# A change to a kernel

A Trainium2 kernel in raw Bass. Each change is traced through the code before it is run; then its result is given, and at the end why.

## The inputs

From the reference program:

~~~python
kernel_name = 'mk_metaformer_d1_conv_nchw512_r4_4e329b'
~~~

The reference program's inputs, by name, type and shape:

~~~text
x: float32 [4, 128, 32, 32]
L0_conv_w_scale1: float32 [32, 128, 1, 1]
L0_conv_gn1_g: float32 [32]
L0_conv_gn1_b: float32 [32]
L0_conv_w_cata: float32 [9, 32, 3, 3]
L0_conv_w_catb: float32 [9, 32, 3, 3]
L0_conv_w_catc: float32 [9, 32, 3, 3]
L0_conv_w_catd: float32 [9, 32, 3, 3]
L0_conv_w_scale2: float32 [32, 160, 1, 1]
L0_conv_gn2_g: float32 [32]
L0_conv_gn2_b: float32 [32]
L0_conv_w_scale3: float32 [128, 32, 1, 1]
L0_conv_gn3_g: float32 [128]
L0_conv_gn3_b: float32 [128]
L0_ffn_gate_w: float32 [8, 128]
L0_ffn_w1: float32 [8, 512, 128]
L0_ffn_b1: float32 [8, 512]
L0_ffn_w2: float32 [8, 128, 512]
L0_ffn_b2: float32 [8, 128]
~~~

## The kernel

This version passes the check below. Parts that the changes do not touch are left out, as marked.

~~~python
from contextlib import ExitStack
import concourse.bass as bass
import numpy as np
from concourse import mybir
from concourse.alu_op_type import AluOpType as ALU
ACT = mybir.ActivationFunctionType
F32 = mybir.dt.float32
F16 = mybir.dt.float16
I32 = mybir.dt.int32
U32 = mybir.dt.uint32
AX_X = mybir.AxisListType.X
P = 128
B, C, HH, WW = 4, 128, 32, 32
HW = HH * WW
T = B * HW
CI = 32
KK = 9
DILS = (1, 4, 8, 12)
ND = len(DILS)
HALF = HW // 2
RH = HH // 2
PT = HW // P
TT = T // P
E, HID = 8, 512
HC = HID // P
NQ = 2 * TT
STEP = 2 * P
NJ = (2 * T + E * (STEP - 1)) // STEP
HT = TT // 2
KA = -(-(T - E * (STEP - 1)) // STEP)
QA = KA * STEP // P
LN_C_EPS, GN_EPS, LN_T_EPS = 1e-6, 1e-5, 1e-5
WHOLE = 1.5 * 2.0 ** 23
# ... lines 34 to 38 left out
COLS = {}
def _cols():
    at = 0
# ... lines 42 to 53 left out
def shape_constants():
    c32 = np.zeros((P, NS - COLS["ident"][0]), np.float32)
    base = COLS["ident"][0]
    def put(name, value, rows=P):
# ... lines 58 to 84 left out
def build(nc, x, small, c16, experts, out):
    ctx = ExitStack()
    with ctx:
        def sb(name, shape, dt=F32):
            return ctx.enter_context(nc.sbuf_tensor(name, shape, dt))
        def sem(name):
            return ctx.enter_context(nc.semaphore(name))
        X = sb("X", [P, T])
# ... lines 93 to 110 left out
        aff = sb("aff", [P, 16])
        FE = sb("FE", [P, 2, PT * B * KK])
        mx = sb("mx", [P, ND, PT * B])
        FHL = sb("FHL", [P, ND, PT * B * KK, 2], F16)
        FT = sb("FT", [P, ND, HW], F16)
        PRF = sb("PRF", [P, 8 * HW + STEP])
# ... lines 117 to 121 left out
        XN_AT = 2 * TT * C - TT * NROW
        XN = SCR[:, XN_AT:2 * TT * C].rearrange("p (t n) -> p t n", n=NROW)
# ... lines 124 to 128 left out
        TOKEN_BANK = (5, 2, 3)
        OHN, RUN = 16, 4
        NRUN = OHN // RUN
        OHR = sb("OHR", [P, 2 * TT * P], F16)[:, :].rearrange("p (m i r n) -> p m i r n", i=NRUN, r=P, n=RUN)
        QB = NQ - QA
        OHQ_A_RAW = WCB[:, :, :, :].rearrange("p a b c -> p (a b c)")[:, 0:2 * TT * QA].rearrange(
            "p (m v i q n) -> p m v i q n", v=2, i=NRUN, q=QA, n=RUN)
        OHQ_A = OHQ_A_RAW[:, :, 0]
        ohq_at = B * HW
        raw_at = ohq_at + TT * QB
        OHQ_B = PRF[:, ohq_at:raw_at].bitcast(F16).rearrange("p (m i q n) -> p m i q n", i=NRUN, q=QB, n=RUN)
        def one_hot_q(buffer, m):
            if buffer is OHQ_A:
                return OHQ_A_RAW[:, m, 1, :, :, :]
            n = OHN * QB // 2
            raw = PRF[:, raw_at + m * n:raw_at + (m + 1) * n] if m < 3 else Z[:, 0:n]
            return raw.bitcast(F16).rearrange("p (i q n) -> p i q n", i=NRUN, n=RUN)
        WIDE = RX[:, TT * (C + E):TT * (C + E) + P * RUN // 2].bitcast(F16)
        IOTA_R = WIDE[:, 0:P * RUN].rearrange("p (r n) -> p r n", n=RUN)
        YIN = SCR[:, 0:2 * TT * C].rearrange("p (t j c) -> p t j c", j=2, c=C)
        CMB = MV[:, 0:2, :].rearrange("p s (i n) -> p s i n", n=C)
        OUT = PR[:, 0:B, :]
        st3 = sb("st3", [P, B, 2, 6])
        mv3 = sb("mv3", [P, 10, B])
        st4 = sb("st4", [P, TT, 6])
        ts = sb("ts", [P, 4, TT])
        gw = sb("gw", [P, 9, TT])
        rN, nb = gw[:, 0, :], ts[:, 3, :]
# ... lines 157 to 162 stand in the diff
        slot = sb("slot", [P, 2 * TT])
        q16, r16 = sb("q16", [P, 2 * TT], F16), sb("r16", [P, 2 * TT], F16)
        NL = NJ - KA
        ge = FHL[:, :, :, :].rearrange("p d g v -> p (d g v)").bitcast(F32)[:, 0:4 * NL * E].rearrange(
            "p (v n) -> p v n", v=4)
        at = sb("at", [P, 4, NJ])
        ati = sb("ati", [P, 2, NJ], I32)
        dsti = sb("dsti", [P, 2, NQ], I32)
        FEW = FE[:, :, :].rearrange("p v n -> p (v n)")
        odd, row_gate = FEW[:, 0:NQ], FEW[:, NQ:2 * NQ]
        oddi = FEW[:, 2 * NQ:3 * NQ].bitcast(I32)
        NR = 8
        NWE = 4
        GX = RX[:, 0:NR * NROW].rearrange("p (r n) -> p r n", r=NR)
        YS = RX[:, NR * NROW:NR * (NROW + C)].rearrange("p (r n) -> p r n", r=NR)
        WE = sb("WE", [P, NWE, NWX])
        XTA, YTA = SCR, PRF
        GF = MV[:, 2:4, :]
        PS = ctx.enter_context(nc.psum_tensor("PS", [P, 8, 512], F32))
# ... lines 182 to 184 left out
        def prm_(name):
            a, b = COLS[name]
            return prm[:, a:b]
# ... lines 188 to 199 left out
        def seen(t, d, k, part_):
            oy, ox = DILS[d] * (k // 3 - 1), DILS[d] * (k % 3 - 1)
            a, b, c, e = part_
# ... lines 203 to 245 left out
        zeros_done, si_done = sem("zeros_done"), sem("si_done")
        qr_done, ohr_done, ohq_done = sem("qr_done"), sem("ohr_done"), sem("ohq_done")
        dest_done, steps_done, pad_done = sem("dest_done"), sem("steps_done"), sem("pad_done")
        first_steps_done = sem("first_steps_done")
        gather_ready = sem("gather_ready")
        g_in = [sem(f"g_in{j}") for j in range(8)]
        y_out = [sem(f"y_out{j}") for j in range(8)]
        xt_done, xtc_done, h_done, gelu_done = sem("xt_done"), sem("xtc_done"), sem("h_done"), sem("gelu_done")
        y_done, yt_done, to_done, ys_done = sem("y_done"), sem("yt_done"), sem("to_done"), sem("ys_done")
# ... lines 255 to 261 stand in the diff
        PLAN = ('SsDssEsss', 'SsDssEsss', 'SsDssEsss', 'SPsPsDsPE')
        TAP = 3 * ((4, 3, 1, 5, 7, 0, 2, 6, 8),) + ((4, 3, 5, 7, 2, 1, 6, 8, 0),)
        LOGIT_TAP = (4, 3, 5, 1, 7, 0, 2, 6, 8)
        CENTRE = KK // 2
        NPR = ND * KK
        PIECES = [(n, part_) for n in range(NPR) for part_ in pieces(n // KK, TAP[n // KK][n % KK])]
# ... lines 268 to 300 left out
                    ACCUMULATE.append((BEGIN[n] + h + (14 if d < ND - 1 else 4), d, "S", h))
        ACCUMULATE.sort(key=lambda a: a[0])
        def accumulated(d, what):
            return 2 + [a[1:] for a in ACCUMULATE].index((d, what, 1))
# ... lines 305 to 311 stand in the diff
        RANKS_AFTER = 2
        ONE_HOTS_AT = {4: (0, 1, 2, 3)}
        def complete(m):
            def with_rests(k):
                whole = NQ // 2 - k
                return STEP * min(m, whole) + STEP * k // E * min(max(m - whole, 0), E)
            return min(with_rests(k) for k in range(E))
        SURE = NQ // 2 - (E - 1)
        def width(j):
            return min(STEP, STEP // E * (NJ - j))
        LAST_WRITE = [min(m for m in range(NJ + 1) if complete(m) >= STEP * (k + 1)) for k in range(NPAIR)]
        def turned_out_by(j):
            begun = (j + 8) // 2 if j < NPAIR - 3 else (NPAIR + 4) // 2 + 3 * (j - NPAIR + 4) // 2
            return min(begun, sum(1 for m in LAST_WRITE if m <= j - OLAG))
        def turned_by(j):
            if j < 0:
                return 1
            return min(NPAIR, j + 3) if j > KA - 3 else min(KA, j + 3)
# ... lines 330 to 332 left out
        def first_layer(j, c):
            at = (c % 2) * STEP
            return PS[:, 2 + 2 * (j % 2) + c // 2, at:at + width(j)]
        IN, OUT_T = PS[:, 0, 0:STEP], PS[:, 1, 0:STEP]
        def second_layer(j):
            return PS[:, 6 if j < KA else 6 + j % 2, 0:width(j)]
        def step_columns(engine, j):
            if j < SURE:
                return slice(j * STEP, (j + 1) * STEP)
            return bass.ds(column(engine, j), width(j))
        def column(engine, j):
            return nc.values_load(ati[0:1, 1, j:j + 1], engines=(engine,), min_val=0, max_val=2 * T,
                                  skip_runtime_bounds_check_because="a step begins at a slot of its expert")
        def load_outputs(engine, b, h):
            t0 = b * PT + h * PT // 2
            engine.dma_start(YIN[:, t0:t0 + PT // 2, :, :].rearrange("p t c n -> p (t c n)"),
                             yr.rearrange("(a p t) n -> a p (t n)", a=2, p=P)[t0 // HT][
                                 :, 2 * (t0 % HT) * C:2 * (t0 % HT + PT // 2) * C]
                             ).then_inc(y_in[2 * b + h], 16)
        block = ctx.enter_context(nc.Block())
        @block.sync
        def _(sp):
            sp.dma_start(prm[:, :], small).then_inc(small_in, 16)
            for b in (1, 3):
                sp.dma_start(X[:, b * HW:(b + 1) * HW], x[b]).then_inc(x_in[b], 16)
            def store_first_rows(b, a, e):
                sp.wait_ge(xn_done, PT * b + e)
                sp.wait_ge(gates_done, 1)
                sp.dma_start(xra.rearrange("(p t) n -> p t n", t=HT)[:, b * PT + a:b * PT + e, :],
                             XN[:, b * PT + a:b * PT + e, :]).then_inc(first_rows_out[b], 16)
            def store_rows(b):
                sp.wait_ge(xn_done, PT * (b + 1))
                sp.wait_ge(gates_done, b // 2 + 1)
                sp.dma_start(xr.rearrange("(a p t) n -> a p t n", a=2, p=P)[b // 2][:, b % 2 * PT:(b % 2 + 1) * PT, :],
                             XN[:, b * PT:(b + 1) * PT, :]).then_inc(rows_out[b], 16)
            def take_expert(j):
                if j == KA:
                    sp.wait_ge(steps_done, 2)
                if j >= NWE:
                    sp.wait_ge(yt_done, j - NWE + 1)
                e = nc.values_load(ati[0:1, 0, j:j + 1], engines=(mybir.EngineType.SP,), min_val=0, max_val=E - 1,
                                   skip_runtime_bounds_check_because="a count of experts passed, or an expert's number")
                sp.dma_start(WE[:, j % NWE, :], experts[:, bass.ds(e, 1), :].rearrange("p e n -> p (e n)")
# ... lines 376 to 380 left out
            sp.wait_ge(first_steps_done, 1)
            take_expert(0)
            store_rows(1)
            for j in range(1, NWE):
                sp.wait_ge(g_in[2 * j - 1], 16)
                take_expert(j)
            for b in range(B // 2, B):
                store_rows(b)
# ... lines 389 to 398 stand in the diff
                    sp.dma_start(out[b][:, h * HALF:(h + 1) * HALF],
                                 OUT[:, b, h * HALF:(h + 1) * HALF]).then_inc(out_done[b], 16)
            for b in range(B):
                sp.wait_ge(out_done[b], 32)
        @block.gpsimd
        def _(pool):
            for t in (WCB, W2B):
                ap = t[:, :, :] if len(t.shape) == 3 else t[:, :, :, :].rearrange("p a b c -> p a (b c)")
                nc.gpsimd.memset(ap, 0.0).then_inc(zero_done, 1)
            for d in range(ND):
                for n in range(d * KK, (d + 1) * KK):
                    if PLAN[d][n % KK] == "s":
# ... lines 411 to 414 left out
                        total = region(d, k)(SUM2[:, d % 2, :])
                        nc.gpsimd.tensor_tensor(total, total, compact(product_buffer(n), d, k), ALU.add).then_inc(ring_used, 1)
            steps = [0]
            def chain(ins):
                steps[0] += 1
                ins.then_inc(pool_step, 1)
                pool.wait_ge(pool_step, steps[0])
            def token_variance():
                s = slice(0, HT)
                me, ve, mo, vo = (st4[:, s, k] for k in (1, 2, 4, 5))
                pool.wait_ge(tstat_done, B // 2)
                chain(nc.gpsimd.tensor_tensor(ts[:, 0, s], me, mo, ALU.subtract))
# ... lines 427 to 437 left out
            nc.gpsimd.tensor_copy(IOTA_R, k16_("iota").unsqueeze(2).to_broadcast([P, P, RUN])).then_inc(wide_done, 1)
            token_variance()
            s = slice(0, HT)
            pool.wait_ge(mask_done, 1)
            chain(nc.gpsimd.tensor_tensor(gw[:, 2, s], gw[:, 5, s], gw[:, 1, s], ALU.subtract))
# ... lines 443 to 448 left out
            def gather(q):
                if q >= NR and q % 2 == 0:
                    pool.wait_ge(row_gate_done, (q - NR) // 2 + 1)
                    pool.sem_inc(pool_held, 1)
                nc.gpsimd.indirect_dma_start(GX[:, q % NR, :], None, xra if q < QA else xr, bass.IndirectOffsetOnAxis(
                    ap=dsti[:, 0, q:q + 1].bitcast(U32), axis=0)).then_inc(g_in[q % NR], 16)
            def scatter(q):
# ... lines 456 to 458 left out
                nc.gpsimd.indirect_dma_start(yr, bass.IndirectOffsetOnAxis(ap=dsti[:, 1, q:q + 1].bitcast(U32), axis=0),
                                             YS[:, q % NR, :], None).then_inc(y_out[q % NR], 16)
            pool.wait_ge(gather_ready, 1)
            pool.sem_inc(pool_held, 1)
            for q in range(QA):
# ... lines 464 to 467 left out
            for q in range(QA - ALONE, 2 * FIRST_SCATTERS):
# ... lines 469 to 472 left out
            pool.sem_inc(pool_held, 1)
            for q in range(QA, NQ):
                gather(q)
                if (q - QA) % 2 == 1:
# ... lines 477 to 485 stand in the diff
        @block.scalar
        def _(act):
            steps = [0]
# ... lines 489 to 527 left out
            def exponential(d):
# ... lines 529 to 531 left out
                nc.scalar.activation(FHL[:, d, :, 0], FE[:, d % 2, :], ACT.Copy).then_inc(fhi_done, 1)
# ... lines 533 to 602 left out
            pairs = [range(PT // 4), range(PT // 4, PT // 2)]
# ... lines 604 to 612 left out
            def turned(k):
                act.wait_ge(xt_done, k + 1)
                nc.scalar.activation(XTA[:, k * STEP:(k + 1) * STEP], IN, ACT.Copy).then_inc(xtc_done, 1)
                act.wait_ge(odd_done, 1 if k < KA else 2)
                for q in (2 * k, 2 * k + 1):
                    row = GX[:, q % NR, :]
# ... lines 619 to 621 left out
            def gelu(j):
                act.wait_ge(w_in[j % NWE], 16 * (j // NWE + 1))
                act.wait_ge(h_done, j + 1)
                for c in range(HC):
                    last = nc.scalar.activation(GF[:, j % 2, c * STEP:c * STEP + width(j)], first_layer(j, c),
                                                ACT.Gelu, bias=part(j, "b1")[:, c:c + 1])
                last.then_inc(gelu_done, 1)
            def finish(j):
                act.wait_ge(y_done, j + 1)
                if j == HT * P // STEP:
                    act.wait_ge(late_sums_done, 1)
                nc.scalar.activation(YTA[:, j * STEP:(j + 1) * STEP], second_layer(j), ACT.Identity,
# ... lines 634 to 644 left out
            for j in range(NJ):
                gelu(j)
                if 1 <= j <= KA:
# ... lines 648 to 650 left out
                for k in range(max(2, turned_by(j - 1)), turned_by(j)):
                    if k == XN_AT // STEP:
                        for b in range(B):
                            act.wait_ge(rows_out[b], 16)
                    turned(k)
                for b, tiles in NORMS_AT.get(j, ()):
                    token_norm(b, tiles)
                if j == 0:
# ... lines 659 to 666 stand in the diff
            def chain(ins):
                steps[0] += 1
                ins.then_inc(dve_step, 1)
                dve.wait_ge(dve_step, steps[0])
            nc.vector.memset(XTA[:, 2 * T:2 * T + STEP], 0.0).then_inc(pad_done, 1)
            dve.wait_ge(small_in, 16)
            a, g = COLS["w1"][0], COLS["gate"][0]
            nc.vector.tensor_copy(RG[:, 0:P], prm_("ident"))
            dve.wait_ge(wmean_done, 1)
            nc.vector.tensor_tensor(WC1[:, :], prm_("w1"), bank(7, CI), ALU.subtract).then_inc(wc_ready, 1)
            nc.vector.tensor_tensor(RG[:, P:P + E], prm_("gate"), PS[:, 7, CI:CI + E], ALU.subtract).then_inc(wc_ready, 1)
            chain(nc.vector.tensor_scalar(WCS[:, 0, :], prm_("wcat"), SW, None, ALU.mult))
            chain(nc.vector.scalar_tensor_tensor(WCS[:, 1, :], prm_("wcat"), SW, WCS[:, 0, :], ALU.mult, ALU.subtract))
            dve.wait_ge(zero_done, 2)
            for b in range(B):
# ... lines 682 to 686 left out
                w2 = prm_("w2").rearrange("p (s o) -> p s o", s=5)
# ... lines 688 to 690 left out
            for h in range(2):
# ... lines 692 to 694 left out
                nc.vector.scalar_tensor_tensor(VAR[:, s], bank(4 + h), LN_C_EPS, MSQ[:, s], ALU.add,
                                               ALU.subtract).then_inc(var_done, 1)
# ... lines 697 to 702 left out
            gn = prm_("gn")
# ... lines 704 to 708 left out
            chain(nc.vector.tensor_tensor(aff[:, 5:6], gn[:, 1:2], aff[:, 5:6], ALU.subtract))
            nc.vector.tensor_scalar(aff[:, 6:8], aff[:, 4:6], SX, None, ALU.mult).then_inc(gaff_done, 1)
            for n, (a, b) in enumerate(ROWS_OF):
# ... lines 712 to 714 left out
                for i in range(2):
# ... lines 716 to 718 left out
                    nc.vector.scalar_tensor_tensor(XP[i][(LO[i],) + inner], XD[r], SX, XP[i][r], ALU.mult,
                                                   ALU.subtract).then_inc(xl_done, 1)
            def softmax(d, step):
# ... lines 722 to 724 left out
                if step == 0:
                    dve.wait_ge(tlog_done, d + 1)
                    nc.vector.tensor_reduce(m, tl, AX_X, ALU.max).then_inc(fmax_done, 1)
                if step == 1:
                    dve.wait_ge(fmax_done, d + 1)
                    nc.vector.tensor_tensor(fe, tl, wide, ALU.subtract).then_inc(fsub_done, 1)
                if step == 2:
                    dve.wait_ge(fexp_done, d + 1)
                    nc.vector.tensor_reduce(m, fe, AX_X, ALU.add).then_inc(fsum_done, 1)
# ... lines 734 to 739 left out
                if step == 5:
                    dve.wait_ge(fhi_done, d + 1)
                    nc.vector.tensor_tensor(FHL[:, d, :, 1], FE[:, d % 2, :], FHL[:, d, :, 0], ALU.subtract).then_inc(fhl_done, 1)
            for step in range(6):
                softmax(0, step)
            for n in range(NPR):
# ... lines 746 to 757 left out
                for g in range(BEGIN[n], BEGIN[n + 1]):
# ... lines 759 to 762 left out
                    size = (b - a) * (e - c)
                    dve.wait_ge(fb_done, g + 1)
                    nc.vector.tensor_tensor(plane(buffer[:, done:done + size], e - c), seen(XD, d, tap, PIECES[g][1]),
                                            plane(bank(FB_BANK[g % 3], size), e - c), ALU.mult).then_inc(prod_done, 1)
                    done += size
                if kind == "E":
                    dve.wait_ge(prod_done, BEGIN[n + 1])
                    (a, b, c, e), (top, _, _, _) = reach(d, tap), reach(d, SUMMED)
                    total = plane(SUM1[:, d % 2, :])[:, a - top:b - top, c:e]
                    nc.vector.tensor_tensor(total, total, compact(OWN, d, tap), ALU.add).then_inc(own_used, 1)
# ... lines 773 to 780 left out
            nc.vector.tensor_tensor(aff[:, 5:6], gn[:, 3:4], aff[:, 5:6], ALU.subtract).then_inc(gn2a_done, 1)
# ... lines 782 to 797 left out
            nc.vector.scalar_tensor_tensor(m[:, 4, :], m[:, 3, :], GN_EPS, m[:, 4, :], ALU.add,
                                           ALU.subtract).then_inc(gn3v_done, 1)
# ... lines 800 to 818 left out
            L, eq, code, oh1, oh2 = (te(g8[:, k, :]) for k in range(5))
            flat8 = g8.rearrange("p k n -> p (k n)")
            zeros, sl = g8[:, 5, :], g8[:, 0, :]
            before = flat8[:, 6 * E * TT:7 * E * TT + 1]
            def choose(a, b):
                n = b - a
                i8 = prm_("iota8").unsqueeze(1).to_broadcast([P, n, E])
                def wide(v):
                    return v[:, a:b].unsqueeze(2).to_broadcast([P, n, E])
                def largest(L, top, first, onehot):
                    chain(nc.vector.tensor_reduce(top[:, a:b], L, AX_X, ALU.max))
                    chain(nc.vector.tensor_tensor(eq[:, a:b, :], L, wide(top), ALU.is_equal))
                    chain(nc.vector.scalar_tensor_tensor(code[:, a:b, :], eq[:, a:b, :], -float(E), i8, ALU.mult, ALU.add))
                    chain(nc.vector.tensor_reduce(first[:, a:b], code[:, a:b, :], AX_X, ALU.min))
                    chain(nc.vector.tensor_tensor(onehot[:, a:b, :], code[:, a:b, :], wide(first), ALU.is_equal))
                dve.wait_ge(tokc_done, b // 2)
                raw = XTL[:, a:b, C:C + E]
# ... lines 836 to 843 stand in the diff
            by_t = lambda v: v.rearrange("p (e t) -> p t e", e=E)
            first_half = lambda v: v.rearrange("p (c t) -> p c t", c=2)[:, :, 0:HT]
            over = g8[:, 1, :]
            def mark(a, b):
                nc.vector.tensor_tensor(by_t(mask16[:, :])[:, a:b, :], oh1[:, a:b, :], oh2[:, a:b, :],
                                        ALU.add).then_inc(mask_done, 1)
            def place(a, b, places, view):
                shape = [P, 2, b - a, E]
                both, coded = (g8[:, k:k + 2, :].rearrange("p c (t e) -> p c t e", e=E)[:, :, a:b, :] for k in (3, 1))
                tile_of = si[:, 0, :].bitcast(F32)
                chain(nc.vector.tensor_tensor(coded, both, by_t(places).unsqueeze(1).to_broadcast(shape), ALU.mult))
                chain(nc.vector.tensor_reduce(slot.rearrange("p (c t) -> p c t", c=2)[:, :, a:b], coded, AX_X, ALU.add))
                chain(nc.vector.tensor_scalar(view(tile_of), view(slot[:, :]), 1.0 / P, 0.5 / P - 0.5, ALU.mult, ALU.add))
                chain(nc.vector.tensor_scalar(view(q16[:, :]), view(tile_of), WHOLE, -WHOLE, ALU.add, ALU.add))
                chain(nc.vector.scalar_tensor_tensor(view(r16[:, :]), view(q16[:, :]), -float(P), view(slot[:, :]), ALU.mult,
                                                     ALU.add))
            def one_hots(ready, buffer, i, m, lo, n):
                s = slice(m * OHN, (m + 1) * OHN)
                def wide(v, k):
                    return v.rearrange("p (i n) -> p i n", n=RUN).unsqueeze(2).to_broadcast([P, NRUN, k, RUN])
                def each(v, k):
                    return v.unsqueeze(1).to_broadcast([P, NRUN, k, RUN])
                nc.vector.tensor_tensor(one_hot_q(buffer, i), each(IOTA_R[:, lo:lo + n, :], n), wide(q16[:, s], n),
                                        ALU.is_equal).then_inc(oh_done, 1)
                nc.vector.tensor_tensor(OHR[:, m, :, :, :], each(IOTA_R, P), wide(r16[:, s], P), ALU.is_equal).then_inc(ohr_done, 1)
# ... lines 869 to 871 left out
            def destinations(half, b, lo, n):
                dve.wait_ge(dest_done, half)
                bits = bank(b, n).bitcast(I32)
                nc.vector.tensor_scalar(dsti[:, 0, lo:lo + n], bits, 14, T - 1, ALU.arith_shift_right,
                                        ALU.bitwise_and).then_inc(gather_ready, 1)
                nc.vector.tensor_scalar(dsti[:, 1, lo:lo + n], bits, 13, 2 * T - 1, ALU.arith_shift_right,
                                        ALU.bitwise_and).then_inc(scatter_ready, 1)
                dve.wait_ge(scatter_ready, half)
                chain(nc.vector.tensor_scalar(oddi[:, lo:lo + n], dsti[:, 1, lo:lo + n], 1, None, ALU.bitwise_and))
# ... lines 881 to 890 stand in the diff
            begin, ends = by_e(counted[:, :-1])[:, :, 0], by_e(counted[:, 1:])[:, :, HT - 1]
            places = sl[:, 0:n]
            chain(nc.vector.tensor_tensor(size, ends, begin, ALU.subtract))
            chain(nc.vector.tensor_scalar(part_, size, 1.0 / STEP, 0.5 / STEP - 0.5, ALU.mult, ALU.add))
            chain(nc.vector.tensor_scalar(full, part_, WHOLE, -WHOLE, ALU.add, ALU.add))
            chain(nc.vector.tensor_scalar(limit, full, float(STEP), None, ALU.mult))
            chain(nc.vector.tensor_tensor_scan(upto, full, full, 0.0, ALU.add, ALU.max))
            chain(nc.vector.scalar_tensor_tensor(base, upto, float(STEP), limit, ALU.mult, ALU.subtract))
            chain(nc.vector.tensor_tensor(edge, begin, limit, ALU.add))
            chain(nc.vector.tensor_tensor(shift, base, begin, ALU.subtract))
            chain(nc.vector.tensor_tensor(places, counted[:, :-1], PS[:, 1, 0:n], ALU.add))
            chain(nc.vector.tensor_tensor(by_e(over[:, 0:n]), by_e(places), edge.unsqueeze(2).to_broadcast([P, E, HT]), ALU.is_ge))
            chain(nc.vector.scalar_tensor_tensor(places, over[:, 0:n], float(4 * T), places, ALU.mult, ALU.add))
            chain(nc.vector.tensor_tensor(by_e(places), by_e(places), shift.unsqueeze(2).to_broadcast([P, E, HT]), ALU.add))
            place(0, HT, places, first_half)
            dve.wait_ge(wide_done, 1)
            for i in range(2):
                one_hots(i + 1, OHQ_A, i, 2 * i, 0, QA)
            passed = ge[:, 0, 0:KA * E].rearrange("p (q e) -> p q e", e=E)
            chain(nc.vector.tensor_tensor(passed, prm_("count")[:, 0:KA].unsqueeze(2).to_broadcast([P, KA, E]),
                                          upto.unsqueeze(1).to_broadcast([P, KA, E]), ALU.is_gt))
            chain(nc.vector.tensor_reduce(at[:, 1, 0:KA], passed, AX_X, ALU.add))
            nc.vector.tensor_copy(ati[:, 0, 0:KA], at[:, 1, 0:KA]).then_inc(first_steps_done, 1)
            destinations(1, 4, 0, QA)
            token_stats(2)
            token_stats(3)
            s = slice(HT, TT)
            me, ve, mo, vo = (st4[:, s, k] for k in (1, 2, 4, 5))
            dve.wait_ge(tstat_done, B)
            chain(nc.vector.tensor_tensor(ts[:, 0, s], me, mo, ALU.subtract))
# ... lines 921 to 927 left out
            choose(HT, TT)
            mark(HT, TT)
            chain(nc.vector.tensor_tensor(gw[:, 2, s], gw[:, 5, s], gw[:, 1, s], ALU.subtract))
            nc.vector.tensor_tensor(gw[:, 2, s], gw[:, 2, s], rN[:, s], ALU.mult).then_inc(gscale_done, 1)
# ... lines 932 to 990 stand in the diff
                nc.vector.tensor_tensor(X[:, s], X[:, s], R3[:, b, :], ALU.add).then_inc(late_sums_done, 1)
            dve.wait_ge(late_sums_done, 2)
            def finish(j):
# ... lines 994 to 997 left out
                nc.vector.tensor_scalar(YTA[:, step_columns(mybir.EngineType.DVE, j)], second_layer(j), part(j, "b2"), None,
                                        ALU.add).then_inc(yt_done, 1)
            def turned_out(k):
                s = 2 * k % NR
                dve.wait_ge(to_done, k + 1)
                dve.wait_ge(row_gate_done, k + 1)
                if 2 * k >= NR:
                    for r in (s, s + 1):
                        dve.wait_ge(y_out[r], 16 * (2 * k // NR))
# ... lines 1007 to 1011 left out
            dve.wait_ge(steps_done, 2)
            for j in range(NJ + OLAG):
# ... lines 1014 to 1017 left out
                if j - OLAG >= KA:
# ... lines 1019 to 1022 left out
            for k in range(turned_out_by(NJ + OLAG - 1), NPAIR):
                turned_out(k)
            def residual(n):
                b, h = divmod(n, 2)
                dve.wait_ge(ot_done, n + 1)
                nc.vector.tensor_tensor(OUT[:, b, h * HALF:(h + 1) * HALF], bank(2 * (b % 2) + h),
                                        X[:, b * HW + h * HALF:b * HW + (h + 1) * HALF], ALU.add).then_inc(fin_done, 1)
            for n in range(2 * B):
# ... lines 1031 to 1037 stand in the diff
                if n >= 1:
                    residual(n - 1)
            residual(2 * B - 1)
        @block.tensor
        def _(pe):
            pe.wait_ge(small_in, 16)
            nc.tensor.matmul(bank(7, CI + E), prm_("avg"), prm[:, COLS["w1"][0]:COLS["gate"][1]],
# ... lines 1045 to 1053 left out
            per_image(0, prm_("avg")[:, 0:CI], X, mean_done, lambda b: pe.wait_ge(x_in[b], 16))
            per_image(4, prm_("avg")[:, 0:CI], XSQ, msq_done, lambda b: pe.wait_ge(xsq_done, b + 1))
            pe.wait_ge(wc_ready, 1)
            per_image(2, WC1[:, :], X, u_done)
            def keep_busy(n, b):
                for _ in range(n):
                    nc.tensor.matmul(bank(b), k16_("ident"), k16_("sel")[:, 0:HALF], start=True, stop=True)
            def logits(d, tap):
# ... lines 1062 to 1064 left out
                for h in range(2):
                    part_ = a, b, c, e = reach(d, k, h * RH, (h + 1) * RH)
                    for i, t in enumerate(XP):
                        last = nc.tensor.matmul(plane(PS[i * (P // 2):(i + 1) * (P // 2), h, :])[:, a - h * RH:b - h * RH, c:e],
                                                WCB[:, k, d, :],
                                                seen(t, d, k, part_), start=(tap == 0), stop=(tap == KK - 1))
                if tap == KK - 1:
                    last.then_inc(logit_done, 1)
            def turn_logits(d, i):
# ... lines 1074 to 1077 left out
                last = nc.tensor.matmul(PS[:, 5, i * B * KK:(i + 1) * B * KK], LOG[:, d % 2, i * P:(i + 1) * P],
                                        prm_("fold"), start=True, stop=True)
# ... lines 1080 to 1122 left out
            for h in range(2):
                for tap, k in enumerate(LOGIT_TAP):
                    part_ = a, b, c, e = reach(0, k, h * RH, (h + 1) * RH)
# ... lines 1126 to 1143 left out
            for g in range(ACCUMULATE[-1][0] + 1):
# ... lines 1145 to 1149 left out
                d, at = divmod(g, 2 * KK)
# ... lines 1151 to 1162 left out
            def tokens(b, groups=range(PT // 2)):
                for g in (b * PT // 2 + i for i in groups):
# ... lines 1165 to 1172 left out
                    for i in range(2):
                        t = 2 * g + i
                        to = PS[:, TOKEN_BANK[g % 3], i * (C + E):(i + 1) * (C + E)]
                        last = nc.tensor.matmul(to, X[:, t * P:(t + 1) * P], RG[:, :], start=True, stop=(b < B // 2))
                        if b >= B // 2:
                            last = nc.tensor.matmul(to, R3[:, b, t % PT * P:(t % PT + 1) * P], RG[:, :], start=False, stop=True)
# ... lines 1179 to 1185 left out
            keep_busy(3, 5)
            pe.wait_ge(gs_done, 1)
            nc.tensor.matmul(bank(4, 2 * B), prm_("group"), mv3[:, 0:2, :], start=True, stop=True).then_inc(gm_done, 1)
            keep_busy(6, 5)
# ... lines 1190 to 1194 left out
            def first_ranks():
                half = mask16[:, :].rearrange("p (e t) -> p e t", e=E)[:, :, 0:HT]
                pe.wait_ge(mask_done, 1)
                nc.tensor.matmul(bank(1, E * HT), k16_("before"), half, start=True, stop=True)
                nc.tensor.matmul(PS[:, 1, E * HT:2 * E * HT], k16_("ones"), half, start=True, stop=True).then_inc(rank_done, 1)
# ... lines 1200 to 1204 left out
            def one_hot(ready, buffer, i, m, out_, first, last_):
                for done in (ohr_done, ohq_done):
                    pe.wait_ge(done, ready)
                for n in range(OHN):
                    last = nc.tensor.matmul(out_, OHR[:, m, n // RUN, :, n % RUN], buffer[:, i, n // RUN, :, n % RUN],
# ... lines 1210 to 1218 stand in the diff
                nc.tensor.matmul(PS[:, 7, E * TT:2 * E * TT], k16_("ones"), mask16[:, :], start=True, stop=True).then_inc(rank_done, 1)
            def turn_in(k):
                if k >= 1:
                    pe.wait_ge(xtc_done, k)
                for i in range(2):
                    q = 2 * k + i
                    pe.wait_ge(g_in[q % NR], 16 * (q // NR + 1))
                    last = nc.tensor.transpose(IN[:, i * P:(i + 1) * P], GX[:, q % NR, 0:C], prm_("ident"))
                last.then_inc(xt_done, 1)
            def hidden(j):
                pe.wait_ge(w_in[j % NWE], 16 * (j // NWE + 1))
                pe.wait_ge(xtc_done, min(j + 1, NPAIR))
                columns = XTA[:, step_columns(mybir.EngineType.PE, j)]
# ... lines 1232 to 1235 left out
            def output(j):
                pe.wait_ge(gelu_done, j + 1)
                if j == KA:
                    pe.wait_ge(scatter_ready, 2)
                if j >= 1:
                    pe.wait_ge(yt_done, j if j < KA else j - 1)
                for c in range(HC):
                    last = nc.tensor.matmul(second_layer(j), part(j, "w2")[:, c * C:(c + 1) * C],
                                            GF[:, j % 2, c * STEP:c * STEP + width(j)], start=(c == 0), stop=(c == HC - 1))
                last.then_inc(y_done, 1)
            def turn_out(k):
# ... lines 1247 to 1249 left out
                for i in range(2):
                    q = 2 * k + i
                    last = nc.tensor.transpose(OUT_T[:, i * P:(i + 1) * P], YTA[:, q * P:(q + 1) * P], prm_("ident"))
# ... lines 1253 to 1256 left out
            for j in range(NJ + OLAG):
                if j == KA:
                    pe.wait_ge(steps_done, 2)
                if j < NJ:
# ... lines 1261 to 1268 left out
                for m in ONE_HOTS_AT.get(j, ()):
                    one_hot(2 + m + 1, OHQ_B, m, m, bank(7, QB), m == 0, m == 3)
                if j < NJ:
                    for k in range(turned_by(j - 1), turned_by(j)):
                        turn_in(k)
                        if k == RANKS_AFTER:
# ... lines 1275 to 1289 stand in the diff
def kernel(**inputs):
    import concourse.bacc as _bacc
    from concourse.bass_utils import run_bass_kernel_spmd as _run
    a = {k.replace("L0_", ""): np.asarray(v) for k, v in inputs.items()}
# ... lines 1294 to 1315 left out
    aps = {k: nc.dram_tensor(k, v.shape, mybir.dt.from_np(v.dtype), kind="ExternalInput").ap() for k, v in arrays.items()}
# ... lines 1317 to 1320 left out
~~~

## The check

Each version is built for the chip and then run in the instruction-level simulator with its race detector on. The run must end, and the outputs must be finite and agree with the reference within bounds. A version can fail by a data race, a semaphore race, a deadlock, NaN or inf, wrong values, a read of memory that it has not written, or a refusal by the build. The simulator fills memory that was never written with NaN and refuses most reads of bytes that still belong to an earlier tile.

## Change 1, to the kernel above

~~~diff
--- before.py
+++ after.py
@@ -157,6 +157,12 @@
         g8 = FT[:, :, :].rearrange("p d n -> p (d n)").bitcast(F32).rearrange("p (k n) -> p k n", k=8)
         mask16 = sb("mask16", [P, E * TT], F16)
         e8 = sb("e8", [P, 22, E])
+        LATE = (HT, 3 * PT)
+        NPH = len(LATE) + 1
+        counted_to = sb("counted_to", [P, NPH - 1, E])
+        by_phase = sb("by_phase", [P, 4 * (NPH + 1), E])
+        passed_by = sb("passed_by", [P, 4, 2 * E])
+        needed = sb("needed", [P, 2 * E], I32)
         ahead = sb("ahead", [P, 2, E * E])
         e8i = sb("e8i", [P, 2, E], I32)
         si = sb("si", [P, 3, 2 * TT], I32)
@@ -255,7 +261,7 @@
         y_in = [sem(f"y_in{i}") for i in range(2 * B)]
         comb_done, ot_done, fin_done = sem("comb_done"), sem("ot_done"), sem("fin_done")
         gates_done, odd_done, row_gate_done = sem("gates_done"), sem("odd_done"), sem("row_gate_done")
-        comb4_done = sem("comb4_done")
+        comb4_done, needed_done = sem("comb4_done"), sem("needed_done")
         dve_step, pool_step = sem("dve_step"), sem("pool_step")
         out_done = [sem(f"out_done{b}") for b in range(B)]
         pool_held = sem("pool_held")
@@ -305,7 +311,7 @@
         NPAIR = NQ // 2
         OLAG = 1
         FIRST_OUT = 4
-        TAIL_FILL = 40
+        TAIL_FILL = 8
         FIRST_SCATTERS = 3
         ALONE = 7 * NR // 4
         NORMS_AT = {0: ((2, range(2, 6)),), 1: ((2, range(6, PT)), (3, range(2))), 2: ((3, range(2, PT)),)}
@@ -389,10 +395,20 @@
                 take_expert(NWE + b - B // 2)
             for j in range(NWE + B // 2, NJ):
                 take_expert(j)
+            sp.wait_ge(needed_done, 1)
+            for k, images in enumerate(((0, 1), (2,))):
+                for g in range(NR // 2):
+                    landed = nc.values_load(needed[0:1, 4 * k + g:4 * k + g + 1], engines=(mybir.EngineType.SP,), min_val=16,
+                                            max_val=16 * NQ // NR,
+                                            skip_runtime_bounds_check_because="16 times a count of pairs, of which there are 16 to 32")
+                    for j in (2 * g, 2 * g + 1):
+                        sp.wait_ge(y_out[j], landed)
+                for b in images:
+                    for h in range(2):
+                        load_outputs(sp, b, h)
             for j in range(NR):
                 sp.wait_ge(y_out[j], 16 * ((NQ - 1 - j) // NR + 1))
-            for b in range(B):
-                load_outputs(sp, b, 0)
+            load_outputs(sp, B - 1, 0)
             for b in range(B):
                 for h in range(2):
                     sp.wait_ge(fin_done, 2 * b + h + 1)
@@ -477,9 +493,8 @@
                     scatter(2 * FIRST_SCATTERS + (q - QA) // 2)
             for q in range(2 * FIRST_SCATTERS + (NQ - QA) // 2, NQ):
                 scatter(q)
-            for n in range(2 * B):
-                if n >= 4:
-                    pool.wait_ge(ot_done, n - 3)
+            for n in range(2 * B - 2, 2 * B):
+                pool.wait_ge(ot_done, n - 3)
                 t, i = (n + 1) * PT // 2 - 1, (n % 2 + 1) * PT // 2 - 1
                 pool.wait_ge(y_in[n], 16)
                 nc.gpsimd.tensor_tensor(CMB[:, n // 2 % 2, i, :], YIN[:, t, 0, :], YIN[:, t, 1, :], ALU.add).then_inc(comb4_done, 1)
@@ -659,8 +674,7 @@
                     later_gates()
             for j in range(NR):
                 act.wait_ge(y_out[j], 16 * ((NQ - 1 - j) // NR + 1))
-            for b in range(B):
-                load_outputs(act, b, 1)
+            load_outputs(act, B - 1, 1)
         @block.vector
         def _(dve):
             steps = [0]
@@ -836,8 +850,10 @@
                 largest(raw, gw[:, 1, :], gw[:, 6, :], oh1)
                 chain(nc.vector.scalar_tensor_tensor(L[:, a:b, :], oh1[:, a:b, :], -1e30, raw, ALU.mult, ALU.add))
                 largest(L[:, a:b, :], gw[:, 5, :], gw[:, 6, :], oh2)
-            (size, full, limit, upto, base, edge, shift, part_, rest, key, first, start, move, nst, nfirst, tend, short,
-             total, rem, edge2, move2) = (e8[:, k, :] for k in range(21))
+            (size, full, limit, base, edge, shift, part_, rest, key, first, short, total, rem) = (e8[:, k, :] for k in range(13))
+            steps_to, ended, began, edges = (by_phase[:, k * (NPH + 1):(k + 1) * (NPH + 1), :] for k in range(4))
+            upto, nst = ended[:, 0, :], steps_to[:, NPH, :]
+            wholes, start = ended[:, NPH, E - 1:E], began[:, NPH, :]
             larger, held = (ahead[:, k, :].rearrange("p (e f) -> p e f", e=E) for k in range(2))
             per_other = lambda v: v.unsqueeze(1).to_broadcast([P, E, E])
             by_e = lambda v: v.rearrange("p (e t) -> p e t", e=E)
@@ -881,10 +897,11 @@
                 nc.vector.tensor_copy(odd[:, lo:lo + n], oddi[:, lo:lo + n]).then_inc(odd_done, 1)
             nc.vector.memset(zeros, 0.0).then_inc(zeros_done, 1)
             nc.vector.memset(before[:, 0:1], 0.0).then_inc(zeros_done, 1)
+            nc.vector.memset(steps_to[:, 0, :], 0.0).then_inc(zeros_done, 1)
             choose(0, HT)
             mark(0, HT)
             dve.wait_ge(rank_done, 1)
-            dve.wait_ge(zeros_done, 2)
+            dve.wait_ge(zeros_done, 3)
             n = E * HT
             counted = before[:, 0:n + 1]
             chain(nc.vector.tensor_tensor_scan(counted[:, 1:], PS[:, 1, n:2 * n], zeros[:, 0:n], 0.0, ALU.add, ALU.max))
@@ -932,59 +949,90 @@
             dve.wait_ge(rank_done, 2)
             n = E * TT
             chain(nc.vector.tensor_tensor_scan(before[:, 1:], PS[:, 7, n:2 * n], zeros, 0.0, ALU.add, ALU.max))
-            begin, ends = by_e(before[:, :-1])[:, :, 0], by_e(before[:, 1:])[:, :, TT - 1]
-            chain(nc.vector.tensor_tensor(size, ends, begin, ALU.subtract))
+            begin, end = by_e(before[:, :-1])[:, :, 0], by_e(before[:, 1:])[:, :, TT - 1]
+            per_phase = lambda v, n: v.unsqueeze(1).to_broadcast([P, n, E])
+            flat = lambda v: v.rearrange("p k e -> p (k e)")
+            chain(nc.vector.tensor_tensor(size, end, begin, ALU.subtract))
             chain(nc.vector.tensor_tensor(rest, size, limit, ALU.subtract))
+            chain(nc.vector.tensor_tensor(edge, begin, limit, ALU.add))
+            for k, t in enumerate(LATE):
+                chain(nc.vector.tensor_tensor(counted_to[:, k, :], by_e(before[:, :-1])[:, :, t], edge, ALU.subtract))
             chain(nc.vector.tensor_scalar(part_, rest, 1.0 / STEP, 0.5 / STEP - 0.5, ALU.mult, ALU.add))
             chain(nc.vector.tensor_scalar(nst, part_, WHOLE, -WHOLE, ALU.add, ALU.add))
+            begun = steps_to[:, 1:NPH, :]
+            chain(nc.vector.tensor_scalar(begun, counted_to[:, :, :], 1.0 / STEP, 0.5 - 0.5 / STEP, ALU.mult, ALU.add))
+            chain(nc.vector.tensor_scalar(begun, begun, WHOLE, -WHOLE, ALU.add, ALU.add))
+            chain(nc.vector.tensor_tensor(begun, begun, per_phase(nst, NPH - 1), ALU.min))
+            of_phase = began[:, 0:NPH, :]
+            chain(nc.vector.tensor_tensor(of_phase, steps_to[:, 1:, :], steps_to[:, 0:NPH, :], ALU.subtract))
+            chain(nc.vector.tensor_tensor_scan(flat(ended[:, 1:, :]), flat(of_phase), flat(of_phase), upto[:, E - 1:E], ALU.add,
+                                               ALU.max))
+            chain(nc.vector.tensor_tensor(of_phase, ended[:, 1:, :], of_phase, ALU.subtract))
             chain(nc.vector.scalar_tensor_tensor(rem, nst, -float(STEP), rest, ALU.mult, ALU.add))
             chain(nc.vector.scalar_tensor_tensor(key, rem, float(E), prm_("iota8"), ALU.mult, ALU.subtract))
             chain(nc.vector.tensor_tensor(larger, per_other(key), key.unsqueeze(2).to_broadcast([P, E, E]), ALU.is_gt))
             chain(nc.vector.tensor_tensor(held, larger, per_other(rem), ALU.mult))
             chain(nc.vector.tensor_reduce(first, held, AX_X, ALU.add))
-            chain(nc.vector.tensor_tensor_scan(tend, nst, nst, upto[:, E - 1:E], ALU.add, ALU.max))
-            chain(nc.vector.tensor_tensor(nfirst, tend, nst, ALU.subtract))
-            chain(nc.vector.scalar_tensor_tensor(start, tend[:, E - 1:E].to_broadcast([P, E]), float(STEP), first, ALU.mult, ALU.add))
-            chain(nc.vector.tensor_tensor(edge, begin, limit, ALU.add))
-            chain(nc.vector.scalar_tensor_tensor(edge2, nst, float(STEP), edge, ALU.mult, ALU.add))
+            chain(nc.vector.scalar_tensor_tensor(start, first, 1.0 / STEP, wholes.to_broadcast([P, E]), ALU.mult, ALU.add))
+            chain(nc.vector.scalar_tensor_tensor(edges, steps_to, float(STEP), per_phase(edge, NPH + 1), ALU.mult, ALU.add))
+            moves = e8[:, 13:13 + NPH + 1, :]
+            chain(nc.vector.tensor_tensor(moves, began, ended, ALU.subtract))
+            chain(nc.vector.tensor_scalar(moves, moves, float(STEP), None, ALU.mult))
             chain(nc.vector.tensor_tensor(shift, base, begin, ALU.subtract))
-            chain(nc.vector.tensor_tensor(move, nfirst, upto, ALU.subtract))
-            chain(nc.vector.tensor_scalar(move, move, float(STEP), None, ALU.mult))
-            chain(nc.vector.scalar_tensor_tensor(move2, tend, -float(STEP), start, ALU.mult, ALU.add))
             chain(nc.vector.tensor_tensor(sl, before[:, :-1], bank(7, n), ALU.add))
-            over2 = g8[:, 2, :]
-            for past, at_, by in ((over, edge, move), (over2, edge2, move2)):
-                chain(nc.vector.tensor_tensor(by_e(past), by_e(sl), at_.unsqueeze(2).to_broadcast([P, E, TT]), ALU.is_ge))
-                chain(nc.vector.tensor_tensor(by_e(past), by_e(past), by.unsqueeze(2).to_broadcast([P, E, TT]), ALU.mult))
+            shape = [P, NPH + 1, E, TT]
+            past = FHL[:, :, :, :].rearrange("p d g v -> p (d g v)").bitcast(F32)[:, 0:(NPH + 1) * n]
+            past4 = past.rearrange("p (k e t) -> p k e t", k=NPH + 1, e=E)
+            chain(nc.vector.tensor_tensor(past4, by_e(sl).unsqueeze(1).to_broadcast(shape),
+                                          edges.unsqueeze(3).to_broadcast(shape), ALU.is_ge))
+            chain(nc.vector.tensor_tensor(past4, past4, moves.unsqueeze(3).to_broadcast(shape), ALU.mult))
             chain(nc.vector.tensor_tensor(by_e(sl), by_e(sl), shift.unsqueeze(2).to_broadcast([P, E, TT]), ALU.add))
+            chain(nc.vector.tensor_reduce(over, past.rearrange("p (k n) -> p n k", k=NPH + 1), AX_X, ALU.add))
             chain(nc.vector.tensor_tensor(sl, sl, over, ALU.add))
-            chain(nc.vector.tensor_tensor(sl, sl, over2, ALU.add))
             place(0, TT, sl, lambda v: v)
             for m in range(4):
                 one_hots(2 + m + 1, OHQ_B, m, m, QA, QB)
             chain(nc.vector.tensor_reduce(total, larger, AX_X, ALU.add))
-            chain(nc.vector.tensor_tensor(total, total, tend[:, E - 1:E].to_broadcast([P, E]), ALU.add))
-            chain(nc.vector.scalar_tensor_tensor(short, total, -float(STEP), start, ALU.mult, ALU.add))
-            chain(nc.vector.tensor_scalar(part_[:, 0:1], tend[:, E - 1:E], float(E), None, ALU.add))
+            chain(nc.vector.tensor_tensor(total, total, wholes.to_broadcast([P, E]), ALU.add))
+            chain(nc.vector.tensor_tensor(short, start, total, ALU.subtract))
+            chain(nc.vector.tensor_scalar(short, short, float(STEP), None, ALU.mult))
+            chain(nc.vector.tensor_scalar(part_[:, 0:1], wholes, float(E), None, ALU.add))
             step = at[:, 0, KA:NJ]
             chain(nc.vector.tensor_scalar(step, prm_("count")[:, KA:NJ], part_[:, 0:1], -1.0, ALU.min, ALU.add))
-            whole, within, past, prod = (ge[:, v, :].rearrange("p (q e) -> p q e", e=E) for v in range(4))
+            destinations(2, 7, QA, QB)
+            shape = [P, NL, NPH + 1, E]
+            whole = ge.rearrange("p v n -> p (v n)").rearrange("p (q k e) -> p q k e", q=NL, e=E)
+            within, prod = (g8[:, 1 + v, 0:NL * E].rearrange("p (q e) -> p q e", e=E) for v in range(2))
             each_step = lambda v: v.unsqueeze(1).to_broadcast([P, NL, E])
-            wide_step = step.unsqueeze(2).to_broadcast([P, NL, E])
-            destinations(2, 7, QA, QB)
-            chain(nc.vector.tensor_tensor(whole, wide_step, each_step(upto), ALU.is_ge))
-            chain(nc.vector.tensor_tensor(past, wide_step, each_step(tend), ALU.is_ge))
-            chain(nc.vector.tensor_tensor(whole, whole, past, ALU.add))
-            chain(nc.vector.tensor_tensor(whole, whole, each_step(prm_("weight")), ALU.mult))
-            chain(nc.vector.tensor_tensor(within, wide_step, each_step(total), ALU.is_equal))
+            chain(nc.vector.tensor_tensor(whole, step.unsqueeze(2).unsqueeze(3).to_broadcast(shape),
+                                          ended.unsqueeze(1).to_broadcast(shape), ALU.is_ge))
+            chain(nc.vector.tensor_tensor(whole, whole, prm_("weight").unsqueeze(1).unsqueeze(1).to_broadcast(shape), ALU.mult))
+            chain(nc.vector.tensor_reduce(at[:, 1, KA:NJ], whole.rearrange("p q k e -> p q (k e)"), AX_X, ALU.add))
+            chain(nc.vector.tensor_tensor(within, step.unsqueeze(2).to_broadcast([P, NL, E]), each_step(total), ALU.is_equal))
             chain(nc.vector.tensor_tensor(prod, within, each_step(short), ALU.mult))
             chain(nc.vector.tensor_reduce(at[:, 2, KA:NJ], prod, AX_X, ALU.add))
-            chain(nc.vector.tensor_tensor(within, within, each_step(prm_("iota8")), ALU.mult))
-            chain(nc.vector.tensor_tensor(prod, whole, within, ALU.add))
-            chain(nc.vector.tensor_reduce(at[:, 1, KA:NJ], prod, AX_X, ALU.add))
-            nc.vector.tensor_copy(ati[:, 0, KA:NJ], at[:, 1, KA:NJ]).then_inc(steps_done, 1)
+            chain(nc.vector.tensor_tensor(prod, within, each_step(prm_("iota8")), ALU.mult))
+            chain(nc.vector.tensor_reduce(at[:, 3, KA:NJ], prod, AX_X, ALU.add))
+            nc.vector.tensor_tensor(ati[:, 0, KA:NJ], at[:, 1, KA:NJ], at[:, 3, KA:NJ], ALU.add).then_inc(steps_done, 1)
             nc.vector.scalar_tensor_tensor(ati[:, 1, KA:NJ], step, float(STEP), at[:, 2, KA:NJ], ALU.mult,
                                            ALU.add).then_inc(steps_done, 1)
+            left, last_row = passed_by[:, 0:2, 0:E], passed_by[:, 0:2, E:2 * E]
+            chain(nc.vector.scalar_tensor_tensor(left, per_phase(nst, NPH - 1), -float(STEP), counted_to[:, :, :], ALU.mult,
+                                                 ALU.add))
+            chain(nc.vector.scalar_tensor_tensor(last_row, left, 1.0 / STEP, per_phase(start, NPH - 1), ALU.mult, ALU.add))
+            chain(nc.vector.tensor_scalar(left, left, 0.0, None, ALU.is_gt))
+            chain(nc.vector.tensor_tensor(last_row, last_row, left, ALU.mult))
+            pairs_, groups_ = passed_by[:, 2, 0:NPH - 1], passed_by[:, 3, 0:(NPH - 1) * 4].rearrange("p (k g) -> p k g", g=4)
+            chain(nc.vector.tensor_reduce(pairs_, last_row, AX_X, ALU.max))
+            chain(nc.vector.tensor_tensor(pairs_, pairs_, ended[:, 1:NPH, E - 1], ALU.max))
+            chain(nc.vector.tensor_scalar(pairs_, pairs_, 0.5 - 0.5 / STEP, None, ALU.add))
+            chain(nc.vector.tensor_scalar(pairs_, pairs_, WHOLE, -WHOLE, ALU.add, ALU.add))
+            chain(nc.vector.tensor_tensor(groups_, pairs_.unsqueeze(2).to_broadcast([P, NPH - 1, 4]),
+                                          prm_("iota8")[:, 0:4].unsqueeze(1).to_broadcast([P, NPH - 1, 4]), ALU.subtract))
+            chain(nc.vector.tensor_scalar(groups_, groups_, 0.25, 0.75 - 0.375, ALU.mult, ALU.add))
+            chain(nc.vector.tensor_scalar(groups_, groups_, WHOLE, -WHOLE, ALU.add, ALU.add))
+            nc.vector.tensor_scalar(needed[:, 0:(NPH - 1) * 4], passed_by[:, 3, 0:(NPH - 1) * 4], 16.0, None,
+                                    ALU.mult).then_inc(needed_done, 1)
             dve.wait_ge(tok_done, B * PT // 2)
             for b in range(B // 2, B):
                 s = slice(b * HW, (b + 1) * HW)
@@ -1031,7 +1079,7 @@
                 b, h = divmod(n, 2)
                 if n >= 4:
                     dve.wait_ge(ot_done, n - 3)
-                t, i, m = n * PT // 2, h * PT // 2, PT // 2 - 1
+                t, i, m = n * PT // 2, h * PT // 2, PT // 2 - (b == B - 1)
                 dve.wait_ge(y_in[n], 16)
                 nc.vector.tensor_tensor(CMB[:, b % 2, i:i + m, :], YIN[:, t:t + m, 0, :], YIN[:, t:t + m, 1, :],
                                         ALU.add).then_inc(comb_done, 1)
@@ -1210,9 +1258,10 @@
                                             start=(first and n == 0), stop=(last_ and n == OHN - 1))
                 if last_:
                     last.then_inc(dest_done, 1)
+            keep_busy(8, 7)
             for i in range(2):
                 one_hot(i + 1, OHQ_A, i, 2 * i, bank(4, QA), i == 0, i == 1)
-            keep_busy(12, 7)
+            keep_busy(24, 7)
             def ranks():
                 pe.wait_ge(mask_done, 2)
                 nc.tensor.matmul(bank(7, E * TT), k16_("before"), mask16[:, :], start=True, stop=True)
@@ -1275,15 +1324,16 @@
                             ranks()
             for k in range(turned_out_by(NJ + OLAG - 1), NPAIR):
                 turn_out(k)
-            keep_busy(TAIL_FILL, 5)
             for b in range(B):
+                if b == B - 1:
+                    keep_busy(TAIL_FILL, 5)
                 for h in range(2):
                     if b >= 2:
                         pe.wait_ge(fin_done, 2 * (b - 2) + h + 1)
                     pe.wait_ge(comb_done, 2 * b + h + 1)
                     for i in range(PT // 2):
-                        if i == PT // 2 - 1:
-                            pe.wait_ge(comb4_done, 2 * b + h + 1)
+                        if b == B - 1 and i == PT // 2 - 1:
+                            pe.wait_ge(comb4_done, h + 1)
                         last = nc.tensor.transpose(PS[:, 2 * (b % 2) + h, i * P:(i + 1) * P],
                                                    CMB[:, b % 2, h * PT // 2 + i, :], prm_("ident"))
                     last.then_inc(ot_done, 1)
~~~

### Trace

1. Hunks in diff order.
 - New names: `LATE=(16,24)`, `NPH=3`, `counted_to`, `by_phase`, `passed_by`, `needed`.
 - Semaphore `needed_done` is added. `TAIL_FILL` goes from 40 to 8.
 - SP loads images 0 and 1, then 2, after register-valued waits on `y_out`. Image 3 half 0 follows the full waits.
 - Pool combines only for n=6,7. ACT loads only image 3 half 1.
 - `e8` names are cut to 13. A `steps_to[:,0]` memset is added, and `zeros_done` is awaited at 3.
 - DVE plans steps by phase and computes `needed`. The DVE combine width is 4 tiles, or 3 for b=3.
 - PE: `keep_busy(8,7)` is added, 12 becomes 24, the tail filler moves to b==3, and the `comb4_done` wait applies only for b==3.

2. Constants. T=4096, TT=32, HT=16, STEP=256, NJ=10232//256=39, KA=ceil(2056/256)=9, QA=18, NQ=64, NL=30. New SBUF is 64+512+256+64=896 bytes per partition. The total cannot be formed from the printed lines.

3. Do the aliased scratch areas hold the new shapes? FHL is 4·288·2 F16, which is 1152 fp32. `past` takes 4·256=1024 and `whole` takes 30·4·8=960, the same as `ge`. `within` and `prod` take 240 of the 256 words of g8 rows 1 and 2. `place` used those rows as `coded`, and its ops are chained before. `passed` was last read in the first half, under chain. `moves` is e8 13:17, and the thirteen names use 0..12. All fit.

4. Are the operands legal? `past4` and `whole` have three free dims, as `one_hots` already uses. All are SBUF except `bank(7, n)`, which is one PSUM input. `flat(ended[:,1:,:])` merges contiguous rows. Each in-place op covers the same elements in and out.

5. Initialisation. `ended[:,0]` is `upto`, written by the first-half scan. `steps_to[:,0]` is the memset, closed by `dve.wait_ge(zeros_done, 3)` with three increments before it. `steps_to` row 3 is `nst` and rows 1 and 2 are `begun`. `began` rows 0..2 are `of_phase` and row 3 is `start`, written before `moves`. No row is read unwritten.

6. Slot arithmetic. `begun` is a ceiling: x=0 gives 0.498→0, x=1 gives 0.502→1, x=256 gives 1.498→1. It is capped by `min` with nst, so phases are non-negative. A slot past edge k moves by `began[k]-ended[k]`. For k=0 that takes `upto` to the phase start. For k=3 it takes the end of the last whole step to `start = wholes + first/256`. The sums telescope even when a phase has no step. Multiples of 1/256 stay exact in fp32, so slots agree with the step list.

7. Expert number. The old form summed `prm_("weight")` over passed `upto` and `tend`, and added the rest's iota. The new form sums the same weights over four rows of `ended`. The weight's values are left out. The old two-row form needs a full row to sum to zero, which also makes four rows right. `at` has four rows, so `at[:,3]` exists and both addends are chained before `ati`.

8. `needed`. `left` counts rows beyond whole steps, and `last_row` is `start+left/256`, masked by `left>0`. The max with `ended[:,1:NPH,E-1]` and a ceiling gives pairs p. For group g the value is round((p-g)/4+0.375): p-g=1→1, 4→1, 5→2, 32→8. Times 16 the maximum is 128=`16 * NQ // NR`. With p at least 16 for image 1 and 24 for image 2, the minimum is at least 64. The ranges hold.

9. Does an intermediate value of `y_out[j]` identify which scatters landed? The Trainium skill's DMA page warns that two DMAs in flight sharing one semaphore break this. Here `turned_out` has `dve.wait_ge(y_out[r], 16 * (2 * k // NR))` before the slot's rows are rewritten and scattered again. Only one scatter per semaphore is in flight, so the value is unambiguous.

10. YIN aliases XTA (`SCR`). Loading images 0 and 1 overwrites columns 0..4095, pairs 0..15, while later steps still run. Having p≥16 landed means those pairs passed hidden, gelu, output, turn_out and scatter. Image 2 covers columns 4096..6143, pairs 16..23, and p≥24. Static steps up to 23 are therefore finished. Dynamic steps j≥25 read columns at or above 25·256=6400. `turned(k)` for k≥24 writes at 6144 or more. The overlap closes by the p bounds.

11. DRAM `yr` is now read while later scatters write other rows. Can the bytes meet? Rows of tokens in tiles below 16 (or 24) all sit in pairs below p, and each destination is unique, so the actual bytes are disjoint. A detector treating an indirect destination as the whole tensor would object. The separate `xra` beside `xr` hints at such caution. Yet up to eight scatters on separate semaphores write `yr` at once, and their completion is not ordered. The Trainium skill does not say how a checker treats this, so it remains the main risk.

12. Tail on PE. For b=0, banks 0 and 1 are written after `comb_done`, whose DVE instruction follows every DVE `turned_out` in strict FIFO order. IN was consumed by ACT before those pairs were computed. CMB uses MV[0:2] and GF uses MV[2:4], which are disjoint. OUT over PRF is written after `ot_done`, and PE has issued all its turn_outs before those transposes.

13. Counts. `y_in` gets one load per n: SP n=0..6, ACT n=7. `comb4_done` reaches 1 at n=6 and 2 at n=7, matching `h + 1`. Pool waits `ot_done` 3 and 4, the users of the same CMB slot in b=1. DVE m is 4 for b<3, so no tile is missing. For b=3 tile 4 of each half is Pool's.

14. Deadlock? SP waits `needed_done` after all `take_expert` calls, and DVE computes it before its step loop without needing SP's later loads. The removed ACT loads had no other dependants. `keep_busy(8,7)` writes bank 7 after `first_ranks` waited on `mask_done`. Readers in the left-out lines cannot be checked. The later `rank_done` matmul follows on the same engine.

15. Weighing: the arithmetic, aliases and counts close. The riskiest new access is the early load of `yr` into YIN. It is closed by `sp.wait_ge(y_out[j], landed)` with p covering all rows of the image. What remains is a conservative race report on `yr`. The forecast is a pass.

Verdict before the run: it passes the check (chance of passing: 70 in 100).

### Result

The version was refused by the build.

~~~text
loaded_wait: it waits on a semaphore against a value that is loaded from memory and that nothing bounds; a chip waits for ever on a negative one: load it with value_load(min_val=, max_val=), which asserts them, or wait against max(value, 0): ['SP_tmp_load_needed_429', 'SP_tmp_load_needed_434', 'SP_tmp_load_needed_439', 'SP_tmp_load_needed_444', 'SP_tmp_load_needed_453', 'SP_tmp_load_needed_458', 'SP_tmp_load_needed_463', 'SP_tmp_load_need
~~~

## Trying a fix

The message says that SP waits on a semaphore against values loaded from memory that nothing bounds, since a negative one would wait for ever. Its names, `SP_tmp_load_needed_429` to `SP_tmp_load_needed_463`, are seven, and the eighth is cut. The two outer passes times `NR // 2` = 4 groups make eight loads of `needed`, each the target of two `sp.wait_ge(y_out[j], landed)`. Change 1 added both. Step 8 derives the range, but `skip_runtime_bounds_check_because` likely leaves `min_val` and `max_val` as claims without an assertion. A repair can make the program assert that range. Dropping the skip at this one load covers all sixteen waits. The loads in `take_expert` and `column` give an expert or a column, not a wait's count, so they stay.

~~~diff
--- before.py
+++ after.py
@@ -400,6 +400,5 @@
                 for g in range(NR // 2):
                     landed = nc.values_load(needed[0:1, 4 * k + g:4 * k + g + 1], engines=(mybir.EngineType.SP,), min_val=16,
-                                            max_val=16 * NQ // NR,
-                                            skip_runtime_bounds_check_because="16 times a count of pairs, of which there are 16 to 32")
+                                            max_val=16 * NQ // NR)
                     for j in (2 * g, 2 * g + 1):
                         sp.wait_ge(y_out[j], landed)
~~~

With the skip gone, the load should assert 16 to 128 before each wait, as the message asks. Step 8's arithmetic gives at least 64 and at most 128, so the assertion should hold. New risks are the optional nature of the dropped argument and the assertion's extra SP registers. The refusal came before any simulation, so a race report on `yr` or on `YIN` may still be hidden. That second fault weighs most. Chance of passing: 66 in 100.

The patched version passed the check.

The run confirms that dropping the skip argument meets the build's rule, and the check reported no race on `yr` or `YIN` behind the refusal; the patched version was not run on a chip. By step 8's arithmetic the loaded values were in range before the patch too, so the patch leaves the counts waited for as they were and adds the assertion of their range. The patch cures the fault, keeps the early loads and every wait, and gives up nothing of the change. Waiting against `max(value, 0)`, which the message also offers, was not tried.

## Why change 1 failed

The deciding rule stands in the build's message: a wait on a semaphore may take a value loaded from memory only where the program itself bounds that value. Limits that are stated but not asserted do not count. Before the change, every printed wait used a number known when the kernel is built, so the rule had nothing to object to.

On a chip. The build refuses this version, so no program exists and nothing reaches a chip.

The trace in hindsight. Step 8 recomputed the range of `needed` and closed with "The ranges hold". That arithmetic is right, but it shows only that the data are in range, not that the program bounds the loaded register. The argument `skip_runtime_bounds_check_because` stood in the same call and was never quoted.

Step 9 then took the waits on `landed` as a question of scatter order alone, and step 15 leaned on them as the closing line. Step 15's "What remains is a conservative race report on `yr`" was false, since the unasserted bounds of `landed` remained too. What could have been seen is that the printed register loads before the change serve as slices. Among the printed lines, this was the first wait on a loaded value.

Step 12 says `OUT` lies over `PRF`. The printed line is `OUT = PR[:, 0:B, :]`, and the relation of `PR` to `PRF` is left out, so the printed lines do not settle it. Step 4 names `bank(7, n)` as the only operand outside SBUF, but the scan in the same block also reads `PS[:, 7, n:2 * n]`; that is the scan's one PSUM input, so nothing turned on it. The `yr` race feared in step 11 did not stop the patched version, which keeps the same early loads and passed.

To carry over. When a change makes a semaphore wait depend on a value loaded from memory, check that the program bounds that value: either the load asserts its limits, or, as the message also allows, the wait is against `max(value, 0)`. Limits given beside `skip_runtime_bounds_check_because` do not count for a wait, even if the arithmetic proves them.
